# A change to a kernel

A Trainium2 kernel in raw Bass. Each change is traced through the code before it is run; then its result is given, and at the end why.

## The inputs

From the reference program:

~~~python
kernel_name = 'mk_conv_preact_d1_conv_nchw256_r2_0708f7'
_drawn_inputs = setup_inputs
def setup_inputs(seed: int=0):
    np.random.seed(seed)
    _w = jnp.asarray
    def _rec_inputs():
        import jax
        import jax.numpy as jnp
        _gk = jax.random.key(seed)
        x = 7.22e-05 + 1 * jax.random.normal(jax.random.fold_in(_gk, 1), (32, 128, 32, 32), jnp.float32)
        return x
    x = _rec_inputs()
    def _L0_conv_setup():
        import jax, jax.numpy as jnp
        import numpy as np
        EPS = 1e-05
        def _bn(x, gamma, beta, axes, ch_shape):
            mean = jnp.mean(x, axis=axes, keepdims=True)
            var = jnp.var(x, axis=axes, keepdims=True)
            xn = (x - mean) * jax.lax.rsqrt(var + EPS)
            return xn * gamma.reshape(ch_shape) + beta.reshape(ch_shape)
        key = jax.random.key(seed)
        ks = jax.random.split(key, 5)
        b, d, n1, n2 = (32, 128, 32, 32)
        k_dim, h, v = (16, 4, 32)
        n = n1 * n2
        m = n
        std_kv = 1.0 / np.sqrt(d)
        std_q = 1.0 / np.sqrt(d * k_dim)
        return {'x': jax.random.normal(ks[0], (b, d, n1, n2), jnp.float32), 'Wq': jax.random.normal(ks[1], (k_dim * h, d), jnp.float32) * std_q, 'Wk': jax.random.normal(ks[2], (k_dim, d), jnp.float32) * std_kv, 'Wv': jax.random.normal(ks[3], (v, d), jnp.float32) * std_kv, 'E': jax.random.normal(ks[4], (n, m, k_dim), jnp.float32), 'gamma_v': jnp.ones((m,), jnp.float32), 'beta_v': jnp.zeros((m,), jnp.float32), 'gamma_q': jnp.ones((k_dim,), jnp.float32), 'beta_q': jnp.zeros((k_dim,), jnp.float32)}
    _L0_conv_all = _L0_conv_setup()
    _L0_conv_in = {k: v for k, v in _L0_conv_all.items() if k in ('Wq', 'Wk', 'Wv', 'E', 'gamma_v', 'beta_v', 'gamma_q', 'beta_q')}
    del _L0_conv_all
    return {'x': x, 'L0_conv_Wq': _L0_conv_in['Wq'], 'L0_conv_Wk': _L0_conv_in['Wk'], 'L0_conv_Wv': _L0_conv_in['Wv'], 'L0_conv_E': _L0_conv_in['E'], 'L0_conv_gamma_v': _L0_conv_in['gamma_v'], 'L0_conv_beta_v': _L0_conv_in['beta_v'], 'L0_conv_gamma_q': _L0_conv_in['gamma_q'], 'L0_conv_beta_q': _L0_conv_in['beta_q']}
def setup_inputs(seed=0):
    import zlib
    import numpy as np
    out = dict(_drawn_inputs(seed))
    spreads = {'L0_conv_gamma_v': (1.0, 0.2),
     'L0_conv_beta_v': (0.0, 0.1),
     'L0_conv_gamma_q': (1.0, 0.2),
     'L0_conv_beta_q': (0.0, 0.1)}
    factors = {'L0_conv_Wk': 8.0}
    for name, (base, spread) in spreads.items():
        noise = np.random.default_rng([zlib.crc32(name.encode()), seed]).standard_normal(out[name].shape)
        drawn = base * np.exp(spread * noise) if base else spread * noise
        out[name] = jnp.asarray(drawn.astype(out[name].dtype))
    for name, factor in factors.items():
        out[name] = (out[name] * factor).astype(out[name].dtype)
    return out
~~~

## The kernel

This version passes the check below. Parts that the changes do not touch are left out, as marked.

~~~python
import concourse.bass as bass
from concourse import mybir
from contextlib import ExitStack
def lambda_conv_kernel(nc: bass.Bass, x, Wq, Wk, Wv, E, gamma_v, beta_v, gamma_q, beta_q, out):
    f32 = mybir.dt.float32
    f32r = mybir.dt.float32r
    ALU = mybir.AluOpType
    ACT = mybir.ActivationFunctionType
    AX = mybir.AxisListType
    P = 128
    B, C, H, W = x.shape
    D = C
    J = H * W // D
    N = H * W
    KD = Wk.shape[0]
    NH = Wq.shape[0] // KD
    V = Wv.shape[0]
    A = P // V
    G = B // A
    BV = B * V
    BH = B * NH
    QC, KC = KD * NH, KD
    PC = QC + KC + V
    TN = P // KD
    TILES = N // TN
    PAIRS = TILES // 2
    HALF = P // 2
    BANK = 512
    MJ = J // 2
    BC = BV // 2
    NP = 7
    PPB = 4
    BLOCKS = PAIRS // PPB
    BN = PPB * 2 * TN
    QT = 4
    GB = 4
    SLOTS = 3 * GB
    MAIN = 2 * GB
    BATCHES = [(0, GB // 2), (GB // 2, GB // 2)] + [(b, GB) for b in range(GB, B, GB)]
    QS = 3
    GN_C = C // 32
    EPS = 1e-5
    ctx = ExitStack()
    def sb(name, shape, dt=f32, stack=ctx):
        return stack.enter_context(nc.sbuf_tensor(name, shape, dt))
    with ctx:
        same_k = sb("same_k", [P, P])
        row_mask = sb("row_mask", [P, TN])
        fold = sb("fold", [P, KD])
        ones = sb("ones", [P, 1])
        inv_p = sb("inv_p", [P, 1])
        gam_v = sb("gam_v", [P, J])
        bet_v = sb("bet_v", [P, J])
        gam_q = sb("gam_q", [P, 1])
        bet_q = sb("bet_q", [P, 1])
        gn_var = sb("gn_var", [P, SLOTS])
        gn_sq = sb("gn_sq", [P, SLOTS])
        gn_bias = sb("gn_bias", [P, SLOTS])
        gn_out = sb("gn_out", [P, SLOTS, 3])
        gn_rstd = sb("gn_rstd", [P, SLOTS])
        minus_half = sb("minus_half", [P, SLOTS])
        q_stats = sb("q_stats", [P, KD, A, 6])
        v_mv = sb("v_mv", [P, J, 2])
        v_var = sb("v_var", [P, J])
        v_rstd = sb("v_rstd", [P, J])
        v_scale = sb("v_scale", [P, J])
        v_tmp = sb("v_tmp", [P, J])
        v_shift = sb("v_shift", [P, J])
        q_mv = sb("q_mv", [P, KD, 2])
        q_in = sb("q_in", [P, 2, TN, KD])
        q_sq = sb("q_sq", [P, KD])
        q_out = sb("q_out", [P, 2])
        q_tmp = sb("q_tmp", [P, 4])
        q_scale = sb("q_scale", [P, 1])
        q_shift = sb("q_shift", [P, 1])
        inv_sum = sb("inv_sum", [P, B // TN])
        e_nat = sb("e_nat", [P, 2, 2 * TN, J * KD])
        s_buf = sb("s_buf", [P, 2, MJ, TN, KD])
        early = ExitStack()
        x_more = sb("x_more", [P, SLOTS - MAIN, J * D], stack=early)
        early.close()
        e_hi = sb("e_hi", [P, NP, MJ, TN, KD], f32r)
        e_lo = sb("e_lo", [P, NP, MJ, TN, KD], f32r)
        early = ExitStack()
        top_level = sb("top_level", [P, J // 2, G, KD], stack=early)
        level = sb("level", [P, J // 2, G, KD], stack=early)
        early.close()
        content = sb("content", [P, BV])
        early = ExitStack()
        bn6 = sb("bn6", [P, SLOTS, 2, 2, 3], stack=early)
        v_stats = sb("v_stats", [P, J, A + 1, 6], stack=early)
        early.close()
        q_blk = sb("q_blk", [P, 2 * QT, BH])
        early = ExitStack()
        ident = sb("ident", [P, P], stack=early)
        group_avg = sb("group_avg", [P, P], stack=early)
        w_rows = sb("w_rows", [PC, D], stack=early)
        w_cols = sb("w_cols", [D, PC], stack=early)
        early.close()
        head = sb("head", [P, BC])
        early = ExitStack()
        keys = sb("keys", [P, J, G, A, KD], stack=early)
        early.close()
        res = sb("res", [P, G * NH, 2 * BN])
        early = ExitStack()
        exp_sum = sb("exp_sum", [P, B * KD], stack=early)
        lam_diag = sb("lam_diag", [P, BV], stack=early)
        key_max = sb("key_max", [P, G, KD], stack=early)
        key_top = sb("key_top", [P, 1], stack=early)
        key_diag = sb("key_diag", [P, P], stack=early)
        key_spread = sb("key_spread", [P, G, KD], stack=early)
        ones_sq = sb("ones_sq", [P, P], stack=early)
        early.close()
        q_diag = sb("q_diag", [P, 2, B * NH * TN])
        qn = sb("qn", [P, 2, BH])
        early = ExitStack()
        v_nat = sb("v_nat", [P, J, BV], stack=early)
        inner = ExitStack()
        x_main = sb("x_main", [P, MAIN, J * D], stack=inner)
        x_t = sb("x_t", [D, 2, J * C], stack=inner)
        q_nat = sb("q_nat", [P, QS, J, KD, G, NH], stack=inner)
        inner.close()
        t_raw = sb("t_raw", [P, 3, MJ, BC], stack=early)
        early.close()
        b_lo = sb("b_lo", [P, J, BV], f32r)
        t_lo = sb("t_lo", [P, 3, MJ, BC], f32r)
        v_hi = sb("v_hi", [P, NP, MJ, BC], f32r)
        pos = sb("pos", [P, 2, BV])
        ps_a = ctx.enter_context(nc.psum_tensor("ps_a", [P, 2, BV], f32))
        ps_b = ctx.enter_context(nc.psum_tensor("ps_b", [P, 2, BV], f32))
        q_dram = nc.dram_tensor("q_dram", (C, A, J * KD, G * NH), f32).ap()
        bank_a, bank_b, bank_c = ps_a[:, 0, 0:BANK], ps_a[:, 0, BANK:BV], ps_a[:, 1, 0:BANK]
        bank_d = ps_a[:, 1, BANK:BV]
# ... lines 134 to 136 left out
        V_HI_SLOT = [0, 2, 3, 1, 4, 6, 5]
        B12_HI_SLOT, B12_LO_SLOT = 1, 6
        FIRST_SLOTS = ((0, 1, 2, 3), (0, 1, 4, 5))
        def raw_block(t, half, col):
            return t[:, half * MJ:(half + 1) * MJ, col * BC:(col + 1) * BC]
        def value_raw(i):
            return (raw_block(v_nat, 0, 0), t_raw[:, 1], t_raw[:, 0], raw_block(v_nat, 0, 1),
                    raw_block(v_nat, 1, 0), t_raw[:, 2], raw_block(v_nat, 1, 1))[i]
        def value_lo(i):
            return (raw_block(b_lo, 0, 0), t_lo[:, 1], t_lo[:, 0], raw_block(b_lo, 0, 1),
                    raw_block(b_lo, 1, 0), t_lo[:, 2], raw_block(b_lo, 1, 1))[i]
        def value_hi(i):
            return v_hi[:, V_HI_SLOT[i]]
        def e_block(slot, tile, half):
            return e_nat[:, slot, tile * TN:(tile + 1) * TN, half * MJ * KD:(half + 1) * MJ * KD
                         ].rearrange("p n (j k) -> p j n k", j=MJ)
        def e_source(i, slot):
            return (e_block(slot, 0, 0), s_buf[:, 1], s_buf[:, 0], e_block(slot, 1, 0),
                    e_block(slot, 0, 1), e_block(slot, 1, 1), e_block(slot, 0, 1))[i]
        def first_block(n, slot):
            return e_block(slot, n % 2, n // 2)
        BANK_OF = (bank_a, bank_a, bank_b, bank_a, bank_c, bank_a, bank_b)
        STARTS = (True, False, True, False, True, False, False)
        STOPS = (False, False, False, False, True, True, True)
        def x_in(s):
            return x_main[:, s] if s < MAIN else x_more[:, s - MAIN]
        def slots(k):
            b, count = BATCHES[k]
            return slice(b % SLOTS, b % SLOTS + count)
        def sem(name):
            return ctx.enter_context(nc.semaphore(name))
# ... lines 168 to 209 left out
        first_summed = sem("first_summed")
        lam_summed = sem("lam_summed")
        lam_zeroed = sem("lam_zeroed")
        lam_masked = sem("lam_masked")
        lam_spread = sem("lam_spread")
        content_ready = sem("content_ready")
        q_moments = sem("q_moments")
        q_averaged = sem("q_averaged")
        q_var_ready = sem("q_var_ready")
        q_rstd_ready = sem("q_rstd_ready")
        q_affine = sem("q_affine")
        e_loaded = [sem(f"e_loaded{i}") for i in range(2)]
        s_ready = sem("s_ready")
        e_hi_ready = sem("e_hi_ready")
        e_lo_ready = sem("e_lo_ready")
        product_done = sem("product_done")
        evacuated = sem("evacuated")
        q_blk_loaded = [sem(f"q_blk_loaded{i}") for i in range(2)]
        qn_ready = sem("qn_ready")
        q_diag_ready = sem("q_diag_ready")
        queried = sem("queried")
        res_loaded = sem("res_loaded")
        res_added = sem("res_added")
        res_stored = sem("res_stored")
        x_v = x.rearrange("b c y z -> c b (y z)")
        e_v = E.rearrange("n (p j) k -> p n (j k)", j=J)
        x_q = x.rearrange("b (h v) y z -> v (b h) (y z)", v=V)
        out_q = out.rearrange("b (h v) y z -> v (b h) (y z)", v=V)
        q_dram_v = q_dram.rearrange("c a p f -> p (c a) f")
        block = ctx.enter_context(nc.Block())
        @block.sync
        def _(sp):
            def load_x(b, i):
                sp.dma_start(x_in(i), x_v[:, bass.ds(b, 1), :]).then_inc(x_loaded[i], 16)
            def held(value):
                return value if isinstance(value, int) else sp.snap(value)
            def load_e(p, slot):
                for h in range(2):
                    n = held(p * (2 * TN) + h * TN)
                    sp.dma_start(e_nat[:, slot, h * TN:(h + 1) * TN],
                                 e_v[:, bass.ds(n, TN), :]).then_inc(e_loaded[slot], 16)
            def load_q(m, buf):
                sp.dma_start(q_blk[:, buf * QT:(buf + 1) * QT, :].rearrange("p c (a f) -> p (c a) f", a=A),
                             q_dram_v[:, bass.ds(held(m * (QT * A)), QT * A), :]).then_inc(q_blk_loaded[buf], 16)
            def load_res(blk):
                at, col = held(blk * BN), held((blk % 2) * BN)
                for a in range(A):
                    sp.dma_start(res[a * V:(a + 1) * V, :, bass.ds(col, BN)],
                                 x_q[:, a * G * NH:(a + 1) * G * NH, bass.ds(at, BN)]).then_inc(res_loaded, 16)
            def store_res(blk, quadrants=range(A)):
                at, col = held(blk * BN), held((blk % 2) * BN)
                for a in quadrants:
                    sp.dma_start(out_q[:, a * G * NH:(a + 1) * G * NH, bass.ds(at, BN)],
                                 res[a * V:(a + 1) * V, :, bass.ds(col, BN)]).then_inc(res_stored, 16)
            def store_q(a):
                sp.wait_ge(proj_read, 8 * a + 8)
                sp.dma_start(q_dram[:, a], q_nat[:, a % QS].rearrange("p j k g h -> p (j k) (g h)")
                             ).then_inc(q_stored[a % QS], 16)
            for i in range(GB // 2):
                load_x(i, i)
            sp.dma_start(w_rows[0:QC, :], Wq).then_inc(weights_loaded, 16)
            sp.dma_start(w_rows[QC:QC + KC, :], Wk).then_inc(weights_loaded, 16)
            sp.dma_start(w_rows[QC + KC:PC, :], Wv).then_inc(weights_loaded, 16)
            for i in range(GB // 2, SLOTS):
                load_x(i, i)
            sp.dma_start(gam_v[:, :], gamma_v.rearrange("(p j) -> p j", j=J)).then_inc(params_loaded, 16)
            sp.dma_start(bet_v[:, :], beta_v.rearrange("(p j) -> p j", j=J)).then_inc(params_loaded, 16)
            for n in range(TN):
                sp.dma_start(gam_q[n * KD:(n + 1) * KD, :], gamma_q.rearrange("(k a) -> k a", a=1)).then_inc(params_loaded, 16)
                sp.dma_start(bet_q[n * KD:(n + 1) * KD, :], beta_q.rearrange("(k a) -> k a", a=1)).then_inc(params_loaded, 16)
            for b in range(B - SLOTS):
                sp.wait_ge(x_transposed, b + 1)
                load_x(b + SLOTS, b % SLOTS)
                if b % G == 2 and b > G:
# ... lines 284 to 288 left out
            for i in range(QS):
                sp.wait_ge(q_stored[i], 16 * len(range(i, A, QS)))
            sp.wait_ge(v_var_ready, 1)
            load_q(0, 0)
            load_q(1, 1)
            sp.wait_ge(lam_summed, 1)
            load_res(0)
            load_res(1)
            def pair_loads(p, i, blk, first, last):
                if not (last and i >= PPB - 2):
                    sp.wait_ge(e_lo_ready, p * NP + NP)
                    load_e(p + 2, i % 2)
                if i == 1 and not first:
                    sp.wait_ge(res_added, blk * PPB)
                    store_res(blk - 1)
                if i == 2 and not first and not last:
                    sp.wait_ge(res_stored, blk * (16 * A))
                    load_res(blk + 1)
                if i % 2 == 1 and not last:
                    sp.wait_ge(qn_ready, p * 2 + 2)
                    load_q(blk * 2 + i // 2 + 2, i // 2)
            for i in range(PPB):
                pair_loads(i, i, 0, True, False)
            with sp.Fori(1, BLOCKS - 1) as blk:
                for i in range(PPB):
                    pair_loads(blk * PPB + i, i, blk, False, False)
            for i in range(PPB):
                pair_loads((BLOCKS - 1) * PPB + i, i, BLOCKS - 1, False, True)
            for a in range(A):
                sp.wait_ge(res_added, PAIRS - 1 + a + 1)
                store_res(BLOCKS - 1, quadrants=[a])
            sp.wait_ge(res_stored, BLOCKS * 16 * A)
        @block.gpsimd
        def _(pool):
            steps = [0]
            def link(ins):
                steps[0] += 1
                ins.then_inc(pool_step, 1)
                pool.wait_ge(pool_step, steps[0])
            pool.memset(ident[:], 0.0).then_inc(memsets, 1)
            pool.memset(group_avg[:], 1.0 / (4 * GN_C)).then_inc(memsets, 1)
            pool.memset(row_mask[:], 1.0).then_inc(memsets, 1)
            pool.memset(ones[:], 1.0).then_inc(consts, 1)
            pool.memset(inv_p[:], 1.0 / P).then_inc(consts, 1)
# ... lines 333 to 344 left out
            pool.affine_select(out=row_mask[:], in_=row_mask[:], compare_op=ALU.is_ge, fill=0.0, base=KD - 1,
                               pattern=[[KD, TN]], channel_multiplier=-1).then_inc(consts, 1)
            pool.memset(ones_sq[:], 1.0).then_inc(ones_ready, 1)
            def norm_images(k):
                sl = slots(k)
                pool.wait_ge(gn_read, k + 1)
                link(pool.tensor_tensor(gn_sq[:, sl], gn_out[:, sl, 1], gn_out[:, sl, 1], ALU.mult))
                link(pool.tensor_tensor(gn_var[:, sl], gn_out[:, sl, 0], gn_out[:, sl, 2], ALU.add))
                link(pool.tensor_tensor(gn_var[:, sl], gn_var[:, sl], gn_sq[:, sl], ALU.subtract))
                link(pool.tensor_tensor(gn_rstd[:, sl], gn_var[:, sl], minus_half[:, sl], ALU.pow))
                link(pool.tensor_tensor(gn_bias[:, sl], gn_out[:, sl, 1], gn_rstd[:, sl], ALU.mult))
                for i in range(sl.start, sl.stop):
                    xi = x_in(i)
                    pool.tensor_scalar(xi, xi, gn_rstd[:, i:i + 1], gn_bias[:, i:i + 1],
                                       ALU.mult, ALU.add).then_inc(x_normed, 1)
            def shift_keys(a):
                pool.wait_ge(key_spread_ready, a + 1)
                pool.tensor_tensor(keys[:, :, :, a], keys[:, :, :, a], key_spread[:].unsqueeze(1).to_broadcast([P, J, G, KD]),
                                   ALU.subtract).then_inc(keys_shifted, 1)
            def sum_keys(a):
                pool.wait_ge(keys_exp, a + 1)
                if a > 0:
                    pool.wait_ge(exp_summed, a)
                link(pool.tensor_tensor(level[:], keys[:, 0:4, :, a], keys[:, 4:8, :, a], ALU.add))
                link(pool.tensor_tensor(level[:, 0:2], level[:, 0:2], level[:, 2:4], ALU.add))
                of_a = exp_sum[:].rearrange("p (g a k) -> p g a k", a=A, k=KD)[:, :, a]
                pool.tensor_tensor(of_a, level[:, 0], level[:, 1], ALU.add).then_inc(exp_summed, 1)
            def values_rstd():
                pool.wait_ge(v_var_ready, 1)
                pool.tensor_tensor(v_rstd[:], v_var[:], minus_half[:, 0:J], ALU.pow).then_inc(v_rstd_ready, 1)
            def queries_rstd():
                pool.wait_ge(q_var_ready, 1)
                pool.tensor_tensor(q_tmp[:, 1:2], q_tmp[:, 0:1], minus_half[:, 0:1], ALU.pow).then_inc(q_rstd_ready, 1)
            def e_sums(p, slot, loads, first=False):
                pool.wait_ge(e_loaded[slot], loads)
                if not first:
                    pool.wait_ge(e_lo_ready, p * NP - NP + 3)
                pool.tensor_tensor(s_buf[:, 0], e_block(slot, 1, 0), e_block(slot, 1, 1), ALU.add).then_inc(s_ready, 1)
                pool.wait_ge(s_ready, p * 4 - 7)
                pool.tensor_tensor(s_buf[:, 1], s_buf[:, 0], e_block(slot, 0, 0), ALU.subtract).then_inc(s_ready, 1)
                a21 = e_block(slot, 1, 0)
                pool.tensor_tensor(a21, e_block(slot, 0, 0), a21, ALU.subtract).then_inc(s_ready, 1)
            def e_last_sum(p, slot):
                pool.wait_ge(e_lo_ready, p * NP + 5)
                pool.wait_ge(s_ready, p * 4 - 6)
                a12 = e_block(slot, 0, 1)
                pool.tensor_tensor(a12, a12, s_buf[:, 1], ALU.subtract).then_inc(s_ready, 1)
            def diag(t, slot):
                pool.wait_ge(qn_ready, t + 1)
                pool.tensor_tensor(q_diag[:, slot].rearrange("p (q n) -> p q n", n=TN),
                                   qn[:, slot].unsqueeze(2).to_broadcast([P, BH, TN]),
                                   row_mask[:].unsqueeze(1).to_broadcast([P, BH, TN]),
                                   ALU.mult).then_inc(q_diag_ready, 1)
            for k in range(len(BATCHES)):
                norm_images(k)
                if k == 5:
                    shift_keys(0)
                if k == 7:
                    sum_keys(0)
            shift_keys(1)
            shift_keys(2)
            values_rstd()
            sum_keys(1)
            pool.memset(lam_diag[:], 0.0).then_inc(lam_zeroed, 1)
            sum_keys(2)
            sum_keys(3)
            queries_rstd()
            def diags(p):
                diag(p * 2, 0)
                diag(p * 2 + 1, 1)
            def pair(p, i, last):
                if not last:
                    nxt = (i + 1) % 2
                    e_sums(p + 1, nxt, ((p + 1) // 2) * 32 + 32)
                pool.wait_ge(queried, p)
                diags(p)
                if not last:
                    e_last_sum(p + 1, nxt)
            pool.wait_ge(lam_spread, 1)
            diags(0)
            e_sums(2, 0, 64, first=True)
            pool.wait_ge(queried, 1)
            diags(1)
            e_last_sum(2, 0)
            for i in range(2, PPB):
                pair(i, i, False)
            with pool.Fori(1, BLOCKS - 1) as blk:
                for i in range(PPB):
                    pair(blk * PPB + i, i, False)
            for i in range(PPB):
                pair((BLOCKS - 1) * PPB + i, i, i == PPB - 1)
        @block.scalar
        def _(act):
            act.wait_ge(w_transposed, 1)
            nc.scalar.activation(w_cols[:], ps_a[:, 0, 0:PC], ACT.Copy).then_inc(w_ready, 1)
            def read_xt(b, i, first):
                act.wait_ge(x_transposed, b + 1)
                if not (first and i < 2):
                    act.wait_ge(projected, b - 1)
                nc.scalar.activation(x_t[:, i % 2], ps_a[:, i % 2], ACT.Copy).then_inc(xt_ready, 1)
            def read_proj(b, a, i, slot):
                act.wait_ge(projected, b + 1)
                pr = ps_b[:, i % 2].rearrange("p (j f) -> p j f", f=P)
                nc.scalar.activation(v_nat[:, :, i * P + a * V:i * P + (a + 1) * V],
                                     pr[:, :, QC + KC:PC], ACT.Copy).then_inc(values_read, 1)
                nc.scalar.activation(keys[:, :, i, a],
                                     pr[:, :, QC:QC + KC], ACT.Copy)
                nc.scalar.activation(q_nat[:, slot, :, :, i, :],
                                     pr[:, :, 0:QC].rearrange("p j (k h) -> p j k h", h=NH),
                                     ACT.Copy).then_inc(proj_read, 1)
            def exp_keys(a):
                act.wait_ge(keys_shifted, a + 1)
                nc.scalar.activation(keys[:, :, :, a], keys[:, :, :, a], ACT.Exp).then_inc(keys_exp, 1)
            def first_hi(p, n):
                if n == 0:
                    act.wait_ge(e_loaded[p], 32)
                if p == 1 and n < 2:
                    act.wait_ge(half_done, 1)
                ins = nc.scalar.activation(e_hi[:, FIRST_SLOTS[p][n]], first_block(n, p), ACT.Copy)
                ins.then_inc(e_hi_ready, 1 if n < 3 else 4)
            def split_hi(p, i, slot):
                if i == 0:
                    act.wait_ge(e_loaded[slot], (p // 2) * 32 + 32)
                if i in (1, 3, 6):
                    act.wait_ge(s_ready, p * 4 - 8 + {1: 2, 3: 3, 6: 4}[i])
                if isinstance(p, int) and p == 2:
                    if i < 2:
                        act.wait_ge(half_done, 2)
                    elif i < 6:
                        act.wait_ge(first_summed, 4 if i < 4 else 8)
                else:
                    act.wait_ge(product_done, p * NP - 3 * NP + i + 1)
                nc.scalar.activation(e_hi[:, i], e_source(i, slot), ACT.Copy).then_inc(e_hi_ready, 1)
            def values_hi(j):
                s = (0, 4)[j // MJ]
                nc.scalar.activation(v_hi[:, s:s + 2, j % MJ], v_nat[:, j].rearrange("p (c v) -> p c v", c=2), ACT.Identity,
                                     bias=v_shift[:, j:j + 1], scale=v_scale[:, j:j + 1]).then_inc(v_hi_ready, 1)
            def normalise(j):
                act.wait_ge(v_hi_ready, j + 1)
                nc.scalar.activation(v_nat[:, j], v_nat[:, j], ACT.Identity, bias=v_shift[:, j:j + 1],
                                     scale=v_scale[:, j:j + 1]).then_inc(v_normed_act, 1)
            def t_hi(i, n):
                act.wait_ge(t_ready, n)
                nc.scalar.activation(value_hi(i), value_raw(i), ACT.Copy).then_inc(t_hi_ready, 1)
            for a in range(A):
                if a >= QS:
                    act.wait_ge(q_stored[a % QS], 16 * (a // QS))
                    act.wait_ge(q_stats_done, a - QS + 1)
                for i in range(G):
                    read_xt(8 * a + i, i, a == 0)
# ... lines 495 to 503 left out
                        first_hi(0, i // 2 - 1)
            read_proj(B - 1, A - 1, G - 1, (A - 1) % QS)
            first_hi(0, 3)
            exp_keys(2)
            act.wait_ge(v_affine, 1)
            for j in range(MJ):
                values_hi(j)
                if j == 1:
                    exp_keys(3)
            act.wait_ge(q_stored[1], 16)
            act.wait_ge(q_stats_done, 2)
            for j in range(MJ, J):
                values_hi(j)
                normalise(j)
            for n in range(4):
                first_hi(1, n)
            act.wait_ge(lam_spread, 1)
            nc.scalar.activation(content[:], ps_b[:, 1], ACT.Copy).then_inc(content_ready, 1)
            def norm_q(t, slot, off):
                nc.scalar.activation(qn[:, slot].rearrange("p (g a h) -> p g a h", g=G, a=A),
                                     q_blk[:, off].rearrange("p (a g h) -> p g a h", g=G, a=A),
                                     ACT.Identity, bias=q_shift[:], scale=q_scale[:]).then_inc(qn_ready, 1)
            def norm_queries(p, i):
                if i % 2 == 0:
                    act.wait_ge(q_blk_loaded[i // 2], (p // PPB) * 16 + 16)
                for t in range(2):
                    if not (isinstance(p, int) and p == 0):
                        act.wait_ge(q_diag_ready, p * 2 - 1 + t)
                    norm_q(p * 2 + t, t, (i % 4) * 2 + t)
            def pair(p, i, last):
                split_hi(p, 6, i % 2)
                norm_queries(p, i)
                if not last:
                    for n in range(NP - 1):
                        split_hi(p + 1, n, (i + 1) % 2)
            act.wait_ge(q_stored[0], 32)
            act.wait_ge(q_stats_done, A)
            t_hi(1, 2)
            t_hi(2, 2)
            act.wait_ge(q_affine, 1)
            norm_queries(0, 0)
            act.wait_ge(half_done, 2)
            t_hi(3, 4)
            t_hi(5, 3)
            norm_queries(1, 1)
            for n in range(NP - 1):
                split_hi(2, n, 0)
            for i in range(2, PPB):
                pair(i, i, False)
            with act.Fori(1, BLOCKS - 1) as blk:
                for i in range(PPB):
                    pair(blk * PPB + i, i, False)
            for i in range(PPB):
                pair((BLOCKS - 1) * PPB + i, i, i == PPB - 1)
        @block.vector
        def _(dve):
            steps = [0]
            def link(ins):
                steps[0] += 1
                ins.then_inc(dve_step, 1)
                dve.wait_ge(dve_step, steps[0])
            dve.wait_ge(consts, 6)
            link(nc.vector.tensor_reduce(fold[:], ident[:].rearrange("p (m k) -> p k m", k=KD), AX.X, ALU.add))
            nc.vector.tensor_copy(same_k[:].rearrange("p (m k) -> p m k", k=KD),
                                  fold[:].unsqueeze(1).to_broadcast([P, TN, KD])).then_inc(same_k_ready, 1)
            def gn_moments(k, part=None):
                b, count = BATCHES[k]
                for i in part or range(count):
# ... lines 572 to 581 left out
                nc.vector.tensor_scalar(sets[:, :, 1], sets[:, :, 1], -1.0, None, ALU.mult)
                nc.vector.tensor_scalar(sets[:, :, 2], sets[:, :, 2], 4.0 / (J * D), EPS, ALU.mult, ALU.add).then_inc(gn_stats, 1)
            def gn_finish(k):
                dve.wait_ge(gn_summed, k + 1)
                nc.vector.tensor_reduce(gn_out[:, slots(k)], gn_ps[:, 0:12 * BATCHES[k][1]].rearrange("p (b n s) -> p b s n", n=4, s=3),
                                        AX.X, ALU.add).then_inc(gn_read, 1)
            def value_stats(a, at, images=range(G)):
                dve.wait_ge(values_read, 8 * a + images.stop)
                for j in range(J):
                    of_a = v_nat[:, j].rearrange("p (g a v) -> p g a v", a=A, v=V)[:, images.start:images.stop, a]
                    ins = nc.vector.bn_stats(v_stats[:, j, at], of_a)
                return ins
            def some_query_stats(a, ks):
                dve.wait_ge(proj_read, 8 * a + 8)
                for k in ks:
                    ins = nc.vector.bn_stats(q_stats[:, k, a], q_nat[:, a % QS, :, k].rearrange("p j g h -> p j (g h)"))
                return ins
            def split_lo(p, i, slot):
                dve.wait_ge(e_hi_ready, p * NP + i + 1)
                nc.vector.tensor_tensor(e_lo[:, i], e_source(i, slot), e_hi[:, i].bitcast(f32),
                                        ALU.subtract).then_inc(e_lo_ready, 1)
            def first_lo(p, n):
                dve.wait_ge(e_hi_ready, p * NP + (n + 1 if n < 3 else NP))
                nc.vector.tensor_tensor(e_lo[:, FIRST_SLOTS[p][n]], first_block(n, p), e_hi[:, FIRST_SLOTS[p][n]].bitcast(f32),
                                        ALU.subtract).then_inc(e_lo_ready, 1 if n < 3 else 4)
            def value_split_lo(i):
                nc.vector.tensor_tensor(value_lo(i), value_raw(i), value_hi(i).bitcast(f32),
                                        ALU.subtract).then_inc(v_lo_ready, 1)
            def t_split_lo(i, n):
                dve.wait_ge(t_hi_ready, n)
                nc.vector.tensor_tensor(value_lo(i), value_raw(i), value_hi(i).bitcast(f32),
                                        ALU.subtract).then_inc(t_lo_ready, 1)
            def keys_max(a):
                dve.wait_ge(proj_read, 8 * a + 8)
                if a > 0:
                    dve.wait_ge(key_max_turned, a)
                link(nc.vector.tensor_tensor(top_level[:], keys[:, 0:4, :, a], keys[:, 4:8, :, a], ALU.max))
                link(nc.vector.tensor_tensor(top_level[:, 0:2], top_level[:, 0:2], top_level[:, 2:4], ALU.max))
                nc.vector.tensor_tensor(key_max[:], top_level[:, 0], top_level[:, 1], ALU.max).then_inc(key_max_ready, 1)
            def keys_top(a):
                dve.wait_ge(key_max_turned, a + 1)
                link(nc.vector.tensor_reduce(key_top[:], turned_ps, AX.X, ALU.max))
                if a > 0:
                    dve.wait_ge(key_top_spread, a)
                nc.vector.tensor_scalar(key_diag[:], ident[:], key_top[:], None, ALU.mult).then_inc(key_diag_ready, 1)
            def copy_key_top(a):
                dve.wait_ge(key_top_spread, a + 1)
                if a > 0:
                    dve.wait_ge(keys_shifted, a)
                nc.vector.tensor_copy(key_spread[:].rearrange("p g k -> p (g k)"), spread_ps).then_inc(key_spread_ready, 1)
            def group(a):
                value_stats(a, a)
                keys_max(a)
# ... lines 635 to 670 left out
            def evacuate_head(p):
                dve.wait_ge(product_done, p * NP - 2 * NP + 1)
                nc.vector.tensor_tensor(head[:], bank_a, content[:, 0:BC], ALU.add).then_inc(evacuated, 1)
            def evacuate_a(p, n, to, cols):
                dve.wait_ge(product_done, p * NP - 2 * NP + n)
                nc.vector.tensor_tensor(to, bank_a, content[:, cols], ALU.add).then_inc(evacuated, 1)
            left, right = slice(0, BC), slice(BC, BV)
            def evacuate_u2(p):
                evacuate_a(p, 2, pos[:, 0, right], right)
            def evacuate_u3(p):
                evacuate_a(p, 4, pos[:, 1, right], right)
            def evacuate_c22(p):
                dve.wait_ge(evacuated, p * NP + 3)
                nc.vector.tensor_tensor(pos[:, 1, right], bank_b, pos[:, 1, right], ALU.add).then_inc(evacuated, 1)
            def evacuate_c11(p):
                dve.wait_ge(product_done, p * NP - 2 * NP + 5)
                dve.wait_ge(evacuated, p * NP + 1)
                nc.vector.tensor_tensor(pos[:, 0, left], bank_c, head[:], ALU.add).then_inc(evacuated, 1)
            def evacuate_c21(p):
                evacuate_a(p, 6, pos[:, 1, left], left)
            def evacuate_c12(p):
                dve.wait_ge(product_done, p * NP - 2 * NP + 7)
                dve.wait_ge(evacuated, p * NP + 2)
                nc.vector.tensor_tensor(pos[:, 0, right], bank_b, pos[:, 0, right], ALU.add).then_inc(evacuated, 1)
            def evacuate_first(p):
                for n, (bank, t, cols) in enumerate(((bank_d, 1, right), (bank_c, 1, left), (bank_a, 0, left),
                                                     (bank_b, 0, right))):
                    dve.wait_ge(first_summed, p * 4 + n + 1)
                    if n == 0 and p == 1:
                        dve.wait_ge(queried, 1)
                    nc.vector.tensor_tensor(pos[:, t, cols], bank, content[:, cols], ALU.add
                                            ).then_inc(evacuated, 4 if n == 0 else 1)
            def add_out(p, new_block, each=False):
                if new_block:
                    dve.wait_ge(res_loaded, (p // PPB) * (16 * A) + 16 * A)
                dve.wait_ge(queried, p + 1)
                for a in range(A):
                    rows = slice(a * V, (a + 1) * V)
# ... lines 709 to 715 left out
            def lam_scale():
                dve.wait_ge(lam_summed, 1)
                link(nc.vector.reciprocal(inv_sum[:], sum_ps))
                dve.wait_ge(lam_zeroed, 1)
                for g in range(G):
                    s, half = g // 2, g % 2
                    rows = slice(half * HALF, (half + 1) * HALF)
                    nc.vector.scalar_tensor_tensor(
                        lam_diag[rows, g * P:(g + 1) * P].rearrange("p (a v) -> p a v", v=V),
                        ps_b[rows, s // 2, (s % 2) * BANK:(s % 2) * BANK + P].rearrange("p (a v) -> p a v", v=V),
                        inv_sum[rows, s:s + 1], row_mask[rows, half * A:(half + 1) * A].unsqueeze(2).to_broadcast([HALF, A, V]),
                        ALU.mult, ALU.mult).then_inc(lam_masked, 1)
            def query_moments():
                dve.wait_ge(q_stats_done, A)
                for k in range(KD):
                    ins = nc.vector.bn_aggr(q_mv[:, k], q_stats[:, k].rearrange("p a s -> p (a s)"))
                link(ins)
                link(nc.vector.tensor_tensor(q_sq[:], q_mv[:, :, 0], q_mv[:, :, 0], ALU.mult))
                link(nc.vector.tensor_tensor(q_sq[:], q_sq[:], q_mv[:, :, 1], ALU.add))
                nc.vector.tensor_copy(q_in[:, 0], q_mv[:, :, 0].unsqueeze(1).to_broadcast([P, TN, KD]))
                nc.vector.tensor_copy(q_in[:, 1], q_sq[:].unsqueeze(1).to_broadcast([P, TN, KD])).then_inc(q_moments, 1)
            def query_affine():
                dve.wait_ge(q_averaged, 1)
                link(nc.vector.tensor_copy(q_out[:], q_ps))
                link(nc.vector.tensor_tensor(q_tmp[:, 2:3], q_out[:, 0:1], q_out[:, 0:1], ALU.mult))
                link(nc.vector.tensor_tensor(q_tmp[:, 0:1], q_out[:, 1:2], q_tmp[:, 2:3], ALU.subtract))
                nc.vector.tensor_scalar(q_tmp[:, 0:1], q_tmp[:, 0:1], EPS, None, ALU.add).then_inc(q_var_ready, 1)
                dve.wait_ge(q_rstd_ready, 1)
                link(nc.vector.tensor_tensor(q_scale[:], q_tmp[:, 1:2], gam_q[:], ALU.mult))
                link(nc.vector.tensor_tensor(q_tmp[:, 3:4], q_out[:, 0:1], q_scale[:], ALU.mult))
                nc.vector.tensor_tensor(q_shift[:], bet_q[:], q_tmp[:, 3:4], ALU.subtract).then_inc(q_affine, 1)
            for n in range(3):
                first_lo(0, n)
            some_query_stats(2, range(2, 4))
            link(value_stats(A - 1, A, range(GB, G)))
            for j in range(J):
                ins = nc.vector.bn_aggr(v_mv[:, j], v_stats[:, j].rearrange("p a s -> p (a s)"))
            link(ins)
            nc.vector.tensor_scalar(v_var[:], v_mv[:, :, 1], EPS, None, ALU.add).then_inc(v_var_ready, 1)
            keys_max(A - 1)
            dve.wait_ge(v_rstd_ready, 1)
            dve.wait_ge(params_loaded, 16 * (2 + 2 * TN))
            link(nc.vector.tensor_tensor(v_scale[:], v_rstd[:], gam_v[:], ALU.mult))
            link(nc.vector.tensor_tensor(v_tmp[:], v_mv[:, :, 0], v_scale[:], ALU.mult))
            link(nc.vector.tensor_tensor(v_shift[:], bet_v[:], v_tmp[:], ALU.subtract))
            nc.vector.tensor_copy(v_tmp[:], v_shift[:]).then_inc(v_affine, 1)
            keys_top(A - 1)
            dve.wait_ge(key_top_spread, A)
            dve.wait_ge(keys_shifted, A - 1)
            nc.vector.tensor_tensor(keys[:, :, :, A - 1], keys[:, :, :, A - 1],
                                    spread_ps.rearrange("p (g k) -> p g k", k=KD).unsqueeze(1).to_broadcast([P, J, G, KD]),
                                    ALU.subtract).then_inc(keys_shifted, 1)
            first_lo(0, 3)
            for j in range(MJ):
                dve.wait_ge(v_hi_ready, j + 1)
                nc.vector.tensor_scalar(v_nat[:, j], v_nat[:, j], v_scale[:, j:j + 1], v_shift[:, j:j + 1],
                                        ALU.mult, ALU.add).then_inc(v_normed, 1)
            dve.wait_ge(v_normed, MJ)
            link(nc.vector.tensor_tensor(t_raw[:, 0], raw_block(v_nat, 0, 1), raw_block(v_nat, 0, 0), ALU.subtract))
# ... lines 775 to 779 left out
            nc.vector.tensor_tensor(raw_block(b_lo, 0, 0), raw_block(v_nat, 0, 0), v_hi[:, 0].bitcast(f32),
                                    ALU.subtract).then_inc(v_lo_ready, 1)
            nc.vector.tensor_tensor(v_hi[:, B12_LO_SLOT], raw_block(v_nat, 0, 1), v_hi[:, B12_HI_SLOT].bitcast(f32),
                                    ALU.subtract).then_inc(v_lo_ready, 1)
            dve.wait_ge(v_lo_ready, 2)
            lam_scale()
            dve.wait_ge(v_normed_act, J - MJ)
            nc.vector.tensor_tensor(t_raw[:, 1], raw_block(v_nat, 1, 1), t_raw[:, 0], ALU.subtract).then_inc(t_ready, 2)
            dve.wait_ge(t_ready, 2)
            nc.vector.tensor_tensor(t_raw[:, 2], raw_block(v_nat, 1, 0), t_raw[:, 1], ALU.subtract).then_inc(t_ready, 1)
            b12 = raw_block(v_nat, 0, 1)
            nc.vector.tensor_tensor(b12, raw_block(v_nat, 1, 1), b12, ALU.subtract).then_inc(t_ready, 1)
            dve.wait_ge(t_ready, 4)
            dve.wait_ge(lam_half, 2)
# ... lines 794 to 812 left out
            add_out(0, new_block=True)
            def pair(p, i, second, last):
                if not second:
                    evacuate_c12(p - 1)
                split_lo(p, 6, i % 2)
                evacuate_head(p)
                if not last:
                    split_lo(p + 1, 0, (i + 1) % 2)
                add_out(p - 1, new_block=(i == 1))
                evacuate_u2(p)
                if not last:
                    split_lo(p + 1, 1, (i + 1) % 2)
                    split_lo(p + 1, 2, (i + 1) % 2)
                evacuate_u3(p)
                evacuate_c22(p)
                if not last:
                    split_lo(p + 1, 3, (i + 1) % 2)
                evacuate_c11(p)
                if not last:
                    split_lo(p + 1, 4, (i + 1) % 2)
                evacuate_c21(p)
                if not last:
                    split_lo(p + 1, 5, (i + 1) % 2)
# ... lines 836 to 845 left out
        def _(pe):
# ... lines 847 to 850 left out
            def gn_average(k, reads):
                pe.wait_ge(gn_stats, k + 1)
                if reads:
                    pe.wait_ge(proj_read, reads)
                nc.tensor.matmul(gn_ps[:, 0:12 * BATCHES[k][1]], group_avg[:],
                                 bn6[:, slots(k)].rearrange("p b h e s -> p (b h e s)"), start=True, stop=True).then_inc(gn_summed, 1)
            def transpose_image(b, i):
                pe.wait_ge(x_normed, b + 1)
                if b >= 2:
                    pe.wait_ge(xt_ready, b - 1)
                for j in range(J):
                    ins = nc.tensor.transpose(ps_a[:, i % 2, j * C:(j + 1) * C], x_in(b % SLOTS)[:, j * D:(j + 1) * D], ident[:])
                ins.then_inc(x_transposed, 1)
            def project(b, i):
                pe.wait_ge(xt_ready, b + 1)
                if i % GB == 1:
                    pe.wait_ge(gn_read, min(b // GB + 3, len(BATCHES)))
                if b >= 2:
                    pe.wait_ge(proj_read, b - 1)
                for j in range(J):
                    ins = nc.tensor.matmul(ps_b[:, i % 2, j * P:j * P + PC], x_t[:, i % 2, j * C:(j + 1) * C], w_cols[:],
                                           start=True, stop=True)
                ins.then_inc(projected, 1)
            def turn_key_max(a, reads):
                pe.wait_ge(key_max_ready, a + 1)
                pe.wait_ge(proj_read, reads)
                nc.tensor.transpose(turned_ps, key_max[:].rearrange("p g k -> p (g k)"), ident[:]).then_inc(key_max_turned, 1)
            def spread_key_top(a):
                pe.wait_ge(ones_ready, 1)
                pe.wait_ge(key_diag_ready, a + 1)
                nc.tensor.matmul(spread_ps, ones_sq[:], key_diag[:], start=True, stop=True).then_inc(key_top_spread, 1)
            gn_average(0, 0)
            pe.wait_ge(gn_read, 1)
            gn_average(1, 0)
            pe.wait_ge(w_ready, 1)
            TURNED_AT, SPREAD_AT = {14: 0, 26: 1, 30: 2}, {15: 0, 27: 1, 31: 2}
# ... lines 887 to 918 left out
            def sum_lambdas():
                pe.wait_ge(exp_summed, A)
                for s in range(B // TN):
                    ins = nc.tensor.matmul(sum_ps[:, s:s + 1], exp_sum[:, s * P:(s + 1) * P], ones[:], start=True, stop=True)
                ins.then_inc(lam_summed, 1)
            def spread_content():
                pe.wait_ge(same_k_ready, 1)
                pe.wait_ge(lam_masked, G)
                for s in range(B // TN):
                    cols = slice(s * TN * V, (s + 1) * TN * V)
                    ins = nc.tensor.matmul(ps_b[:, 1, cols], same_k[:], lam_diag[:, cols], start=True, stop=True)
                ins.then_inc(lam_spread, 1)
            def average_queries():
                pe.wait_ge(q_moments, 1)
                pe.wait_ge(lam_masked, G)
                pe.wait_ge(content_ready, 1)
                for s in range(2):
                    ins = nc.tensor.matmul(q_ps[:, s:s + 1], q_in[:, s].rearrange("p n k -> p (n k)"), inv_p[:],
                                           start=True, stop=True)
                ins.then_inc(q_averaged, 1)
            EVACUATED_BEFORE = (-1, 1, 0, 2, -2, 3, 4)
# ... lines 940 to 958 left out
            def product(p, i, first):
                pe.wait_ge(e_lo_ready, p * NP + i + 1)
                pe.wait_ge(evacuated, p * NP + EVACUATED_BEFORE[i])
                if first and i in (1, 2, 3, 5):
                    pe.wait_ge(t_lo_ready, {1: 1, 2: 2, 3: 3, 5: 4}[i])
                hi, lo = value_hi(i), value_lo(i)
                for j in range(MJ):
                    for n, (e, v) in enumerate(((e_hi, hi), (e_lo, hi), (e_hi, lo))):
                        ins = nc.tensor.matmul(BANK_OF[i], e[:, i, j].rearrange("p n k -> p (n k)"), v[:, j],
                                               start=(STARTS[i] and j == 0 and n == 0),
                                               stop=(STOPS[i] and j == MJ - 1 and n == 2), skip_group_check=True)
                ins.then_inc(product_done, 1)
# ... lines 971 to 1011 left out
            def pair(p, first=False):
                product(p, 0, first)
                query(p - 1)
                for i in range(1, NP):
                    product(p, i, first)
# ... lines 1017 to 1022 left out
_INS = ["x", "L0_conv_Wq", "L0_conv_Wk", "L0_conv_Wv", "L0_conv_E", "L0_conv_gamma_v", "L0_conv_beta_v",
        "L0_conv_gamma_q", "L0_conv_beta_q"]
def kernel(**inputs):
# ... lines 1026 to 1031 left out
    for name in _INS:
        a = _np.ascontiguousarray(inputs[name])
        arrays[f"in_{name}"] = a
        args.append(nc.dram_tensor(f"in_{name}", a.shape, _mybir.dt.from_np(a.dtype), kind="ExternalInput").ap())
    shape = arrays["in_x"].shape
    args.append(nc.dram_tensor("out_dram", shape, _mybir.dt.float32, kind="ExternalOutput").ap())
# ... lines 1038 to 1041 left out
~~~

## The check

Each version is built for the chip and then run in the instruction-level simulator with its race detector on. The run must end, and the outputs must be finite and agree with the reference within bounds. A version can fail by a data race, a semaphore race, a deadlock, NaN or inf, wrong values, a read of memory that it has not written, or a refusal by the build. The simulator fills memory that was never written with NaN and refuses most reads of bytes that still belong to an earlier tile.

## Change 1, to the kernel above

~~~diff
--- before.py
+++ after.py
@@ -73,6 +73,8 @@
         q_tmp = sb("q_tmp", [P, 4])
         q_scale = sb("q_scale", [P, 1])
         q_shift = sb("q_shift", [P, 1])
+        q_scale_n = sb("q_scale_n", [P, TN])
+        q_shift_n = sb("q_shift_n", [P, TN])
         inv_sum = sb("inv_sum", [P, B // TN])
         e_nat = sb("e_nat", [P, 2, 2 * TN, J * KD])
         s_buf = sb("s_buf", [P, 2, MJ, TN, KD])
@@ -112,7 +114,6 @@
         ones_sq = sb("ones_sq", [P, P], stack=early)
         early.close()
         q_diag = sb("q_diag", [P, 2, B * NH * TN])
-        qn = sb("qn", [P, 2, BH])
         early = ExitStack()
         v_nat = sb("v_nat", [P, J, BV], stack=early)
         inner = ExitStack()
@@ -225,7 +226,6 @@
         product_done = sem("product_done")
         evacuated = sem("evacuated")
         q_blk_loaded = [sem(f"q_blk_loaded{i}") for i in range(2)]
-        qn_ready = sem("qn_ready")
         q_diag_ready = sem("q_diag_ready")
         queried = sem("queried")
         res_loaded = sem("res_loaded")
@@ -305,7 +305,7 @@
                     sp.wait_ge(res_stored, blk * (16 * A))
                     load_res(blk + 1)
                 if i % 2 == 1 and not last:
-                    sp.wait_ge(qn_ready, p * 2 + 2)
+                    sp.wait_ge(q_diag_ready, p * 2 + 2)
                     load_q(blk * 2 + i // 2 + 2, i // 2)
             for i in range(PPB):
                 pair_loads(i, i, 0, True, False)
@@ -389,12 +389,6 @@
                 pool.wait_ge(s_ready, p * 4 - 6)
                 a12 = e_block(slot, 0, 1)
                 pool.tensor_tensor(a12, a12, s_buf[:, 1], ALU.subtract).then_inc(s_ready, 1)
-            def diag(t, slot):
-                pool.wait_ge(qn_ready, t + 1)
-                pool.tensor_tensor(q_diag[:, slot].rearrange("p (q n) -> p q n", n=TN),
-                                   qn[:, slot].unsqueeze(2).to_broadcast([P, BH, TN]),
-                                   row_mask[:].unsqueeze(1).to_broadcast([P, BH, TN]),
-                                   ALU.mult).then_inc(q_diag_ready, 1)
             for k in range(len(BATCHES)):
                 norm_images(k)
                 if k == 5:
@@ -409,30 +403,19 @@
             sum_keys(2)
             sum_keys(3)
             queries_rstd()
-            def diags(p):
-                diag(p * 2, 0)
-                diag(p * 2 + 1, 1)
-            def pair(p, i, last):
-                if not last:
-                    nxt = (i + 1) % 2
-                    e_sums(p + 1, nxt, ((p + 1) // 2) * 32 + 32)
-                pool.wait_ge(queried, p)
-                diags(p)
-                if not last:
-                    e_last_sum(p + 1, nxt)
-            pool.wait_ge(lam_spread, 1)
-            diags(0)
+            def pair(p, i):
+                nxt = (i + 1) % 2
+                e_sums(p + 1, nxt, ((p + 1) // 2) * 32 + 32)
+                e_last_sum(p + 1, nxt)
             e_sums(2, 0, 64, first=True)
-            pool.wait_ge(queried, 1)
-            diags(1)
             e_last_sum(2, 0)
             for i in range(2, PPB):
-                pair(i, i, False)
+                pair(i, i)
             with pool.Fori(1, BLOCKS - 1) as blk:
                 for i in range(PPB):
-                    pair(blk * PPB + i, i, False)
-            for i in range(PPB):
-                pair((BLOCKS - 1) * PPB + i, i, i == PPB - 1)
+                    pair(blk * PPB + i, i)
+            for i in range(PPB - 1):
+                pair((BLOCKS - 1) * PPB + i, i)
         @block.scalar
         def _(act):
             act.wait_ge(w_transposed, 1)
@@ -519,17 +502,17 @@
                 first_hi(1, n)
             act.wait_ge(lam_spread, 1)
             nc.scalar.activation(content[:], ps_b[:, 1], ACT.Copy).then_inc(content_ready, 1)
-            def norm_q(t, slot, off):
-                nc.scalar.activation(qn[:, slot].rearrange("p (g a h) -> p g a h", g=G, a=A),
-                                     q_blk[:, off].rearrange("p (a g h) -> p g a h", g=G, a=A),
-                                     ACT.Identity, bias=q_shift[:], scale=q_scale[:]).then_inc(qn_ready, 1)
             def norm_queries(p, i):
                 if i % 2 == 0:
                     act.wait_ge(q_blk_loaded[i // 2], (p // PPB) * 16 + 16)
+                if not (isinstance(p, int) and p == 0):
+                    act.wait_ge(queried, p)
                 for t in range(2):
-                    if not (isinstance(p, int) and p == 0):
-                        act.wait_ge(q_diag_ready, p * 2 - 1 + t)
-                    norm_q(p * 2 + t, t, (i % 4) * 2 + t)
+                    spread = q_diag[:, t].rearrange("p (g a h n) -> p n g a h", g=G, a=A, n=TN)
+                    for n in range(TN):
+                        ins = nc.scalar.activation(spread[:, n], q_blk[:, (i % 4) * 2 + t].rearrange("p (a g h) -> p g a h", g=G, a=A),
+                                                   ACT.Identity, bias=q_shift_n[:, n:n + 1], scale=q_scale_n[:, n:n + 1])
+                    ins.then_inc(q_diag_ready, 1)
             def pair(p, i, last):
                 split_hi(p, 6, i % 2)
                 norm_queries(p, i)
@@ -545,8 +528,10 @@
             act.wait_ge(half_done, 2)
             t_hi(3, 4)
             t_hi(5, 3)
+            for n in range(3):
+                split_hi(2, n, 0)
             norm_queries(1, 1)
-            for n in range(NP - 1):
+            for n in range(3, NP - 1):
                 split_hi(2, n, 0)
             for i in range(2, PPB):
                 pair(i, i, False)
@@ -743,7 +728,9 @@
                 dve.wait_ge(q_rstd_ready, 1)
                 link(nc.vector.tensor_tensor(q_scale[:], q_tmp[:, 1:2], gam_q[:], ALU.mult))
                 link(nc.vector.tensor_tensor(q_tmp[:, 3:4], q_out[:, 0:1], q_scale[:], ALU.mult))
-                nc.vector.tensor_tensor(q_shift[:], bet_q[:], q_tmp[:, 3:4], ALU.subtract).then_inc(q_affine, 1)
+                link(nc.vector.tensor_tensor(q_shift[:], bet_q[:], q_tmp[:, 3:4], ALU.subtract))
+                nc.vector.tensor_scalar(q_scale_n[:], row_mask[:], q_scale[:], None, ALU.mult)
+                nc.vector.tensor_scalar(q_shift_n[:], row_mask[:], q_shift[:], None, ALU.mult).then_inc(q_affine, 1)
             for n in range(3):
                 first_lo(0, n)
             some_query_stats(2, range(2, 4))
~~~

### Trace

1. The hunks in order.
 - SBUF: `q_scale_n` and `q_shift_n`, each [P, TN], are added next to `q_shift`.
 - SBUF: `qn` [P, 2, BH] is deleted between `q_diag` and the `early` group that begins with `v_nat`.
 - Semaphore `qn_ready` is deleted; the sync engine's `load_q` gate becomes `q_diag_ready`.
 - GpSimd: `diag`, `diags`, the `lam_spread` and `queried` waits go; `pair` loses its last trip.
 - ScalarE: `norm_queries` writes `q_diag` itself, 8 activations per slot.
 - ScalarE: `split_hi(2, 0..2)` moves before `norm_queries(1, 1)`.
 - VectorE: `query_affine` builds the masked scale and shift.

2. Sizes. x is (32, 128, 32, 32), so P=128, J=8, KD=16, NH=4, V=32, A=4, G=8, BV=1024, BH=128, TN=8. The two new tensors take 32 bytes each per partition. `qn` took 2·128·4 = 1024 bytes. Total space shrinks, so capacity is not in question.

3. New operands. `q_scale_n[:, n:n + 1]` is a [P, 1] SBUF operand, as an activation's scale and bias may be. `row_mask` is [P, 8], so `tensor_scalar(q_scale_n[:], row_mask[:], q_scale[:], ...)` matches in shape. `q_scale` is linked several instructions earlier and `q_shift` now has `link(...)`, so both scalars have landed before they are read. `row_mask` is finished under `consts`, and VectorE began with `dve.wait_ge(consts, 6)`. `q_affine` is on the later of the two VectorE writes.

4. Does `q_diag` get the same values? Formerly q_diag[p, q·8+n] = (s·q+b)·mask[p,n]; now it is q·(s·mask)+b·mask. With a 0/1 mask these agree. The view `"p (g a h n) -> p n g a h"` keeps q as (g a h) with n innermost, and `q_blk` is permuted from (a g h) to (g a h) as before. The 8 trips of n cover all 1024 columns of a slot. The layout is right.

5. Is `q_diag` overwritten while TensorE reads it? Before pair p, `act.wait_ge(queried, p)` requires the query of pair p-1. For p=1 the wait is 1, for p=2 it is 2, and for the last p=63 it is 63. The increment follows trip n=7, so after pair p `q_diag_ready` reaches 2p+2, matching the removed `diag` counts and the new `load_q` wait. That wait also shows `q_blk` rows t=0 and t=1 were consumed. The consumer `query` is partly left out.

6. Removed `pool.wait_ge(lam_spread, 1)` protected `q_diag` against the bytes of `lam_diag`. ScalarE is now the writer and has its own `act.wait_ge(lam_spread, 1)` before `content`, ahead of `norm_queries(0, 0)`. `exp_sum` was read before `lam_summed`, which precedes `lam_masked` and hence `lam_spread`. That protection stands.

7. GpSimd `e_sums(2, 0, 64, first=True)` may now run earlier. It waits for 64 on `e_loaded[0]`; those loads wait for `e_lo_ready` 7, after pair 0's blocks were split. `s_buf` is its own allocation and is not overlaid by an `early` group. The in-place a21 write touches only loaded pair 2. `e_last_sum(2, 0)` waits for `e_lo_ready` 19, meaning block 4 of pair 2 is split, after its source `e_block(slot, 0, 1)` was read.

8. Could the moved `split_hi` deadlock? ScalarE gets to `queried` 1 after products 0..2 of pair 2 have their high parts. Query 0 needs `q_diag_ready` 2, issued earlier by `norm_queries(0, 0)`. Splits 0 and 1 need `half_done` 2, which is waited on above; split 2 needs `first_summed` 4. No printed line makes query 0 depend on ScalarE's later work. The TensorE and VectorE order there is partly left out.

9. The deletion of `qn` also moves addresses. Each `early` group is entered on a stack, closed, and the next permanent tensors start at the same address. Is anything left over past `q_diag`? The group before it, from base 0: `exp_sum` 32·16·4 = 2048, to 2048. `lam_diag` 4096, to 6144. `key_max` 512, to 6656. `key_top` 4, to 6660. `key_diag`, `key_spread` and `ones_sq` 512 each, to 7172, 7684 and 8196. Padding would only push `ones_sq` further, for example to 8224 with 32-byte rounding.

10. `q_diag` is 2·32·4·8·4 = 8192 bytes. Formerly `q_diag` plus `qn` ended at 9216, beyond 8196, so `v_nat` began clear of `ones_sq`. Now `v_nat` begins at 8192. The last element (or more, with padding) of each row of `ones_sq` shares bytes with the start of `v_nat[:, 0]`.

11. Are the two alive together? `pool.memset(ones_sq[:], 1.0)` runs at the start. `read_proj` for image 0 writes `v_nat[:, :, i * P + a * V : ...]`, with i=0, a=0: columns 0..31, so at j=0 it replaces the overlapped end of each row of `ones_sq`. Nothing rewrites `ones_sq`. `spread_key_top(0)` uses it at image 15, and (3) after image 31. All four reads see the overwritten bytes.

12. Is this unordered, hence a race? The memset precedes `x_normed` on GpSimd's queue, and image 0's transpose, copy, projection and read follow from that. TensorE's `project` waits on `proj_read` b-1 before image 15, so the ScalarE write precedes its read. The next write of `v_nat[:, 0]` is VectorE's normalisation, after `dve.wait_ge(key_top_spread, A)`. Accesses are chained, so the damage is deterministic, not a race.

13. Consequence. spread_ps[m, n] is ones_sq[n, m]·key_top[n]. Row m=127, like any other overlapped row, becomes v[n]·top[n] instead of top[n], with v the value of `v_nat` on those bytes. `copy_key_top` spreads that into `key_spread`, and the 8 positions of each such partition are shifted by v·top rather than top. With `L0_conv_Wk` scaled by 8, key deviation is near 8 and top near 26. The factor exp((1-v)·top) is then enormous for many (image, k) pairs, so the softmax over 1024 positions collapses onto such positions or loses them. `content` is wrong well past any bound.

14. Could it overflow? fp32 exp overflows near 88. For one column, the lowest of 128 unit-scale v values is about -2.6, giving about 68 plus a key of 10 to 20. That is usually finite, with some chance of inf. The bytes are initialised, so no NaN fill is read.

15. Forecast: the query rewrite itself holds, but losing `qn`'s 1 KiB lets `v_nat` overwrite the end of `ones_sq` while it is needed. Wrong finite values are expected on every schedule; inf from the exponent is the lesser possibility, and a detector complaint about the overlap less likely still.

Verdict before the run: it gives wrong values (chance of passing: 6 in 100).

### Result

The version read memory that it had not written, or went out of bounds.

~~~text
RuntimeError: Attempt to read data for sbuf tensor ones_sq (id: 62) accessed memory that's potentially conflicting with
  - v_nat (line 45, 
~~~

## Trying a fix

Steps 10 and 11 found this: the message reports a read of `ones_sq` (id 62) that conflicts with `v_nat`, and is cut after "(line 45,". `key_top` pushes the group past `q_diag`'s 8192 bytes; moved out, it leaves exactly 8192, without new aliases.

~~~diff
--- before.py
+++ after.py
@@ -76,4 +76,5 @@
         q_scale_n = sb("q_scale_n", [P, TN])
         q_shift_n = sb("q_shift_n", [P, TN])
+        key_top = sb("key_top", [P, 1])
         inv_sum = sb("inv_sum", [P, B // TN])
         e_nat = sb("e_nat", [P, 2, 2 * TN, J * KD])
@@ -109,5 +110,4 @@
         lam_diag = sb("lam_diag", [P, BV], stack=early)
         key_max = sb("key_max", [P, G, KD], stack=early)
-        key_top = sb("key_top", [P, 1], stack=early)
         key_diag = sb("key_diag", [P, P], stack=early)
         key_spread = sb("key_spread", [P, G, KD], stack=early)
~~~

The group now holds 2048 + 4096 + 4·512 = 8192 bytes, so `v_nat` starts where `ones_sq` ends. `key_top` has its own bytes for the whole kernel, and the total stays below the version with `qn`. The other printed groups fit their successors. The remaining risk is a fault hidden until now, such as the order of query 0 against the moved `split_hi` calls, in partly left-out code. A pass is likely. Chance of passing: 87 in 100.

The patched version passed the check.

The pass confirms that the overlap was the failing version's only fault that the check meets; the patched version was not run on a chip. The patch cures the fault and keeps the whole change, for one permanent 4-byte tensor. The group now fills `q_diag`'s 8192 bytes with none to spare, so any growth brings the overlap back. Declaring `ones_sq` outside the group would also serve. The order of query 0, partly left out, held.

## Why change 1 failed

The deciding rule is the check's own: most reads of bytes that hold another tile's data are refused, and this one was. Before the change, the 1024 bytes of `qn` lay between the end of `q_diag` and `v_nat`, so `v_nat` started at 9216, clear of the closed group. The refused read is likely the matmul of `spread_key_top`; the message names only the two tensors.

A chip would be harmed too (not run): by the code, the matmul takes projected values in place of 1.0 in column 127 and any other overlapped column.

The trace in hindsight. Steps 9 to 11 found the real cause, and the sizes that they add up hold on recount. The forecast of wrong values went wrong in steps 14 and 15. Step 14 closed the checker question with "The bytes are initialised, so no NaN fill is read", which tests only half of the rule. Step 15 then ranked "a detector complaint about the overlap less likely still", with only the question of a race tested, in step 12.

The check, as printed, "refuses most reads of bytes that still belong to an earlier tile". Step 11 had already shown such a read. It stops the run before any value reaches an output, so the numerical damage of step 13 is a later consequence, not the first failure. The values in steps 13 and 14 were not run.

The conclusion of step 12 stands: the accesses are ordered, which rules out a race but does not make the read legal to the checker. Its phrase "The next write of `v_nat[:, 0]`" holds only for columns 0..31, the overlapped ones among them, because `read_proj` for later images writes other columns of j=0 before the normalisation.

To carry over. When a change deletes or resizes an SBUF tensor declared after a closed stack, add up where the next tensor starts against the end of that stack's group. If overlapped bytes of a tensor of the group are read after the newcomer has written them, with no write through the old tensor in between, expect the checker, which refuses most such reads, to stop the run there before any wrong value appears; a read that it lets through takes the newcomer's data.
